# A change to a kernel

A Trainium2 kernel in raw Bass. Each change is traced through the code before it is run; then its result is given, and at the end why.

## The inputs

From the reference program:

~~~python
kernel_name = 'mk_xattn_ffn_d1_seqx_r8_5c5219'
~~~

The reference program's inputs, by name, type and shape:

~~~text
x: float32 [1, 1024, 128]
ctx_1024: float32 [1, 6404, 128]
mask_BxS2_bf1: bool [1, 6404]
L0_xattn_Wq: float32 [128, 1024]
L0_xattn_Wk: float32 [128, 256]
L0_xattn_Wv: float32 [128, 256]
L0_xattn_Wo: float32 [1024, 128]
L0_xattn_rel_pos_bias: float32 [16, 384]
L0_ffn_weight: float32 [128, 128]
L0_ffn_aux_weight1: float32 [128, 128]
L0_ffn_aux_weight2: float32 [128, 128]
L0_ffn_bias: float32 [128]
~~~

## The kernel

This version passes the check below. Parts that the changes do not touch are left out, as marked.

~~~python
from contextlib import ExitStack
import concourse.bass as bass
from concourse import mybir
ALU = mybir.AluOpType
ACT = mybir.ActivationFunctionType
AX = mybir.AxisListType
F32 = mybir.dt.float32
F32R = mybir.dt.float32r
BF16 = mybir.dt.bfloat16
F16 = mybir.dt.float16
I32 = mybir.dt.int32
U8 = mybir.dt.uint8
P = 128
ROWS = 1024
KEYS = 6404
DM = 128
HEADS = 16
GROUPS = 4
REP = HEADS // GROUPS
D = 64
CLIP = 383
ALL_TILES = -(-KEYS // 256) * 2
KEYS_PAD = ALL_TILES * P
PAD_TILES = ALL_TILES - KEYS // P
TILES = -(-KEYS // P)
# ... lines 26 to 28 left out
SPARE_PARTS = 6
assert TILES * P % SPARE_PARTS == 0 and 2 * SPARE_PARTS <= QUERY_ITEMS
ITEM = 2 * P
CTX_PART = 512
CTX_PARTS = KEYS_PAD // CTX_PART
FILL = 4
SLOTS = 3
# ... lines 36 to 43 left out
HALVES = ROWS // UNIT
BLOCKS = UNIT // P
VCOLS = 2 * D + 1
# ... lines 47 to 53 left out
EPS = 1e-5
# ... lines 55 to 61 left out
A_BUFS = 3
# ... lines 63 to 65 left out
STEPS = HALVES * TILES
assert STEPS % S_BUFS == 0 and STEPS % 2 == 0 and P_BUFS % 2 == 0
LEAST = -3.0e38
LAG = 6
# ... lines 70 to 86 left out
assert all(sorted(tiles) == list(range(TILES)) for tiles in TILE_AT)
# ... lines 88 to 93 left out
def seek_order(u):
# ... lines 95 to 105 left out
    assert not near and not far
    return order, at
SEEK = [seek_order(u) for u in range(HALVES)]
ORDER = [order for order, _ in SEEK]
# ... lines 110 to 123 left out
assert all([ORDER[u][i] for i in FAR[u][:BLOCKS]] == [(r, FIRST_PIECE) for r in range(BLOCKS)] for u in range(HALVES))
# ... lines 125 to 127 left out
TABLE = max([t * P + u * UNIT + UNIT for u in range(HALVES) for t in BAND[u]]
            + [ORDER[u][i][1] * PIECE + ORDER[u][i][0] * P + u * UNIT + PIECE for u in range(HALVES) for i in NEAR[u]])
SHIFT = 17
# ... lines 131 to 135 left out
TURN = TILES - SHIFT
assert STEPS % 2 == 0 and TURN % 2 == 0
# ... lines 138 to 140 left out
POOL_STEPS = list(POOL_AT.values())
assert len(set(POOL_STEPS)) == len(POOL_STEPS)
LOW = []
for _s in range(0, STEPS, 2):
    LOW += [(_s, 1), (_s + 1, 1)] if _s in POOL_STEPS else [(_s, 2)]
LOW_DVE = [f for f, n in LOW if f not in POOL_STEPS]
LOW_AT, POOL_AFTER = {}, {}
for _f, _n in LOW:
    if _f not in POOL_STEPS:
# ... lines 150 to 155 stand in the diff
        scr = {"k": nc.dram_tensor("k_scr", [2, GROUPS * D, KEYS_PAD], F16, kind="Internal").ap(),
               "q": nc.dram_tensor("q_scr", [2, HEADS * D, ROWS], F16, kind="Internal").ap(),
               "bias": nc.dram_tensor("bias_scr", [HEADS, TABLE + P], F32, kind="Internal").ap(),
               "v": nc.dram_tensor("v_scr", [GROUPS, P, ALL_TILES * VCOLS], F16, kind="Internal").ap()}
# ... lines 160 to 169 stand in the diff
        self.hilo = ctx.enter_context(nc.sbuf_tensor("k_hilo", [P, kcols], F16))
        self.high = ctx.enter_context(nc.sbuf_tensor("k_high", [P, kcols], F16))
        self.seek = ctx.enter_context(nc.sbuf_tensor("k_seek", [P, kcols], F16))
        self.s_seek = [ctx.enter_context(nc.semaphore(f"a_ks{c}")) for c in range(LOADS)]
        self.s_scores = [ctx.enter_context(nc.semaphore(f"a_k{c}")) for c in range(LOADS)]
    def cols(self, c):
        return slice(c * LOAD, min((c + 1) * LOAD, TILES * P))
    def load_seek(self, sp, scr, g, c):
        sp.dma_start(self.seek[0:D, self.cols(c)], scr["k"][0, bass.ds(g * D, D), self.cols(c)]
                     ).then_inc(self.s_seek[c], 16)
    def load_scores(self, sp, scr, g, c):
        for part, to in enumerate((self.hilo[0:D, self.cols(c)], self.hilo[D:P, self.cols(c)])):
            sp.dma_start(to, scr["k"][part, bass.ds(g * D, D), self.cols(c)]
                         ).then_inc(self.s_scores[c], 16)
        sp.dma_start(self.high[0:D, self.cols(c)], scr["k"][0, bass.ds(g * D, D), self.cols(c)]
                     ).then_inc(self.s_scores[c], 16)
def layer_norm(dve, act, x, xc, sq, st, s_dve, s_act, base_dve, base_act, factor, role):
    mean, var, sd, rs = (st[:, i, :] for i in range(4))
    wide = x.shape
    if role == "act":
        act.wait_ge(s_dve, base_dve + 6)
        act.activation(sd, var, ACT.Sqrt).then_inc(s_act, 1)
        return
    dve.tensor_reduce(mean, x, AX.X, ALU.add).then_inc(s_dve, 1)
    dve.wait_ge(s_dve, base_dve + 1)
    dve.tensor_scalar(mean, mean, -1.0 / DM, None, ALU.mult).then_inc(s_dve, 1)
    dve.wait_ge(s_dve, base_dve + 2)
    dve.tensor_tensor(xc, x, mean.unsqueeze(2).to_broadcast(wide), ALU.add).then_inc(s_dve, 1)
    dve.wait_ge(s_dve, base_dve + 3)
    dve.tensor_tensor(sq, xc, xc, ALU.mult).then_inc(s_dve, 1)
    dve.wait_ge(s_dve, base_dve + 4)
    dve.tensor_reduce(var, sq, AX.X, ALU.add).then_inc(s_dve, 1)
    dve.wait_ge(s_dve, base_dve + 5)
    dve.tensor_scalar(var, var, 1.0 / DM, EPS, ALU.mult, ALU.add).then_inc(s_dve, 1)
    dve.wait_ge(s_act, base_act + 1)
    dve.reciprocal(rs, sd).then_inc(s_dve, 1)
    dve.wait_ge(s_dve, base_dve + 7)
    dve.tensor_scalar(rs, rs, factor, None, ALU.mult).then_inc(s_dve, 1)
    dve.wait_ge(s_dve, base_dve + 8)
    dve.tensor_tensor(xc, xc, rs.unsqueeze(2).to_broadcast(wide), ALU.mult).then_inc(s_dve, 1)
def project(nc, ins, scr, v_scale, keys):
    with ExitStack() as ctx:
        def sb(name, shape, dt):
            return ctx.enter_context(nc.sbuf_tensor(name, shape, dt))
        def sem(name):
            return ctx.enter_context(nc.semaphore(name))
        x = sb("x", [P, ROWS // P, DM], F32)
        xc = sb("xc", [P, ROWS // P, DM], F32)
        sq = sb("sq", [P, ROWS // P, DM], F32)
        st = sb("st", [P, 4, ROWS // P], F32)
        xT = sb("xT", [DM, ROWS], F32)
        ident = sb("ident", [P, P], F32)
        wk = sb("wk", [DM, GROUPS * D], F32)
        wv = sb("wv", [DM, GROUPS * D], F32)
        wq = sb("wq", [DM, HEADS * D], F32)
        cos_q = sb("cos_q", [P, ROWS // P, D], F32)
        sin_q = sb("sin_q", [P, ROWS // P, D], F32)
# ... lines 227 to 231 left out
        ctxT = sb("ctxT", [DM, KEYS_PAD], F32)
# ... lines 233 to 246 left out
        prod = ctx.enter_context(nc.psum_tensor("prod", [P, 2, 512], F32))
        turned = ctx.enter_context(nc.psum_tensor("turned", [P, 2, 512], F32))
        mask_row = sb("mask_row", [P, TILES * P], U8)
        row_const = sb("p_row_const", [P, 3], F32)
        v_ps = ctx.enter_context(nc.psum_tensor("v_ps", [P, 2, 512], F32))
# ... lines 252 to 254 left out
        s_w = sem("p_w")
# ... lines 256 to 259 left out
        s_ln = sem("p_ln")
        s_sqrt = sem("p_sqrt")
# ... lines 262 to 277 left out
        s_out = [sem(f"p_out{i}") for i in range(SLOTS)]
# ... lines 279 to 283 left out
        bias = sb("p_bias", [HEADS, TABLE + P], F32)
# ... lines 285 to 290 left out
        def after(eng, sem_, value):
            if value > 0:
                eng.wait_ge(sem_, value)
# ... lines 294 to 324 left out
        def _(sp):
            def load_context(c):
                cols = slice(c * CTX_PART, (c + 1) * CTX_PART)
                sp.dma_start(ctxT[:, cols], ins["ctxT"][:, cols]).then_inc(s_ctx[c], 16)
            def load_tables(i):
                tiles = TABLE_TILES[i]
                sp.dma_start(cos_k[:, tiles, :], ins["cos_k"][:, tiles, :]).then_inc(s_tab[i], 16)
                sp.dma_start(sin_k[:, tiles, :], ins["sin_k"][:, tiles, :]).then_inc(s_tab[i], 16)
            def store(f, dst, width):
                for part in range(2):
                    src = parts[:, f % SLOTS, part, :].rearrange("p (a n) -> p a n", a=dst(part).shape[1])
                    sp.dma_start(dst(part), src[:, :, 0:width]).then_inc(s_out[f % SLOTS], 16)
            def store_values(i):
                sp.wait_ge(s_vl, 2 * i + 2)
                sp.wait_ge(s_ones, 2 if i == KEY_ITEMS // 2 - 1 else 1)
                cols = slice(i * 4 * VCOLS, (i + 1) * 4 * VCOLS)
# ... lines 341 to 356 left out
            sp.dma_start(x[:, :, :], ins["x"]).then_inc(s_x, 16)
            sp.dma_start(ident[:, :], ins["ident"]).then_inc(s_x, 16)
            sp.dma_start(wk[:, :], ins["wk"]).then_inc(s_w, 16)
            sp.dma_start(wv[:, :], ins["wv"]).then_inc(s_w, 16)
            sp.dma_start(wq[:, :], ins["wq"]).then_inc(s_w, 16)
            sp.dma_start(mask_in[:, :], ins["mask_col"]).then_inc(s_mask, 16)
# ... lines 363 to 369 left out
            sp.dma_start(bias[:, :], ins["bias_ext"]).then_inc(s_bias, 16)
            sp.dma_start(row_const[:, :], ins["row_const"]).then_inc(s_spare, 16)
            sp.dma_start(mask_row[D:P, :], ins["mask_row"][:, 0:TILES * P].to_broadcast([D, TILES * P])
                         ).then_inc(s_spare, 16)
            sp.dma_start(cos_q[:, :, :], ins["cos_q"]).then_inc(s_late, 16)
            sp.dma_start(sin_q[:, :, :], ins["sin_q"]).then_inc(s_late, 16)
            sp.dma_start(valid[:, :], ins["valid"]).then_inc(s_late, 16)
# ... lines 377 to 380 left out
            for slot in range(SLOTS):
                sp.wait_ge(s_out[slot], 32 * len(range(slot, KEY_FILLS, SLOTS)))
            sp.wait_ge(s_rel, 2)
            sp.dma_start(scr["bias"], bias[:, :]).then_inc(s_bout, 16)
            with_values(queries, 0, None, values)
            sp.wait_ge(s_bout, 16)
            for slot in range(SLOTS):
                sp.wait_ge(s_out[slot], 32 * len(range(slot, fill_of(KEY_ITEMS + QUERY_ITEMS - 1) + 1, SLOTS)))
                sp.wait_ge(s_vout[slot], 16 * len(range(slot, KEY_ITEMS // 2, SLOTS)))
        @block.tensor
        def _(pe):
            def project_keys(n):
                pe.wait_ge(s_ctx[n * ITEM // CTX_PART], 16)
                after(pe, s_terms, n - 1)
                for t in range(2):
                    mm = pe.matmul(prod[:, n % 2, t * 256:(t + 1) * 256], ctxT[:, n * ITEM + t * P:n * ITEM + (t + 1) * P],
                                   wk[:, :], start=True, stop=True)
                mm.then_inc(s_proj, 1)
            def transpose_keys(n):
                pe.wait_ge(s_rot, n + 1)
                after(pe, s_lo, n - 1)
                for pair in range(2):
                    for t in range(2):
                        mm = pe.transpose(turned[:, n % 2, (pair * 2 + t) * P:(pair * 2 + t + 1) * P],
                                          rot[:, n % 2, t * 256 + pair * P:t * 256 + (pair + 1) * P],
                                          ident[:, :])
                mm.then_inc(s_turn, 1)
# ... lines 408 to 412 left out
            def transpose_queries(n):
                pe.wait_ge(s_rot, n + 1)
                pe.wait_ge(s_lo, n - 1)
                for pair in range(4):
                    cols = slice(pair * P, (pair + 1) * P)
                    mm = pe.transpose(turned[:, n % 2, cols], rot[:, n % 2, cols], ident[:, :])
                mm.then_inc(s_turn, 1)
            def project_values(v):
# ... lines 421 to 423 left out
                for t in range(2):
                    mm = pe.matmul(v_ps[:, v % 2, t * 256:(t + 1) * 256], ctxT[:, v * ITEM + t * P:v * ITEM + (t + 1) * P],
                                   wv[:, :], start=True, stop=True)
                mm.then_inc(s_v, 1)
            pe.wait_ge(s_w, 48)
# ... lines 429 to 439 left out
            pe.wait_ge(s_ln, 9)
            pe.wait_ge(s_scale, 1)
            for r in range(ROWS // P):
                pe.transpose(x_ps[:, r // 4, r % 4, :], xc[:, r, :], ident[:, :]).then_inc(s_xT, 1)
# ... lines 444 to 446 left out
        def _(dve):
            def terms(n, shape, cos, sin):
# ... lines 449 to 458 left out
                for a, b in ((0, 1), (1, 0)):
                    at = lead + (slice(a * D // 2, (a + 1) * D // 2),)
                    other = lead + (slice(b * D // 2, (b + 1) * D // 2),)
                    mm = dve.tensor_tensor(to[at], src[other], sin[at].to_broadcast(half), ALU.mult)
                mm.then_inc(s_terms, 1)
            def key_terms(n):
                if n * 2 in TABLE_STARTS:
                    dve.wait_ge(s_masked, 2 * TABLE_STARTS.index(n * 2) + 2)
# ... lines 467 to 471 left out
            def low(n):
# ... lines 473 to 475 left out
                dve.scalar_tensor_tensor(out=to[:, 1], in0=turned_of(n), scalar=scale[:, :], in1=to[:, 0],
                                         op0=ALU.mult, op1=ALU.subtract).then_inc(s_lo, 1)
# ... lines 478 to 482 left out
            def scales():
# ... lines 484 to 487 left out
                dve.wait_ge(s_w, 48)
# ... lines 489 to 492 left out
                dve.tensor_reduce(most[:, 3:4], largest[:, :], AX.X, ALU.max).then_inc(s_bnd, 1)
                dve.wait_ge(s_bnd, 4)
                dve.tensor_tensor(weighed[:, 0:1], most[:, 0:1], most[:, 3:4], ALU.mult).then_inc(s_bnd, 1)
                dve.tensor_tensor(weighed[:, 1:2], most[:, 1:2], most[:, 3:4], ALU.mult).then_inc(s_bnd, 1)
                dve.tensor_scalar(weighed[:, 2:3], most[:, 2:3], 1.0, None, ALU.mult).then_inc(s_bnd, 1)
# ... lines 498 to 501 left out
                dve.reciprocal(ratio[:, 0:1], bound[:, 0:1]).then_inc(s_scale, 1)
                dve.wait_ge(s_scale, 2)
                dve.tensor_tensor(ratio[:, 1:2], ratio[:, 0:1], bound[:, 2:3], ALU.mult).then_inc(s_scale, 1)
# ... lines 505 to 511 left out
                dve.reciprocal(ratio[:, 3:4], k_scale[:, :]).then_inc(s_scale, 1)
                dve.wait_ge(s_scale, 6)
                dve.tensor_scalar(q_scale[:, :], ratio[:, 3:4], SCALE, None, ALU.mult).then_inc(s_scale, 1)
# ... lines 515 to 517 left out
                dve.tensor_scalar(power[:, 1:2], power[:, 0:1], 2.0 ** -14, None, ALU.mult).then_inc(s_scale, 1)
                dve.wait_ge(s_scale, 9)
                dve.reciprocal(v_scale[:, :], power[:, 1:2]).then_inc(s_scale, 1)
                dve.wait_ge(s_scale, 10)
                dve.tensor_scalar(wv[:, :], wv[:, :], v_scale[:, :], None, ALU.mult).then_inc(s_wv, 1)
# ... lines 523 to 542 left out
        def _(act):
            def high(n):
# ... lines 545 to 548 left out
                if n % FILL == 0 or n >= KEY_ITEMS and (n - KEY_ITEMS) % FILL == 0:
                    after(act, s_out[f % SLOTS], f // SLOTS * 32)
# ... lines 551 to 559 left out
            def spare_rows(n):
                part = n - KEY_ITEMS
                if part < 2 * SPARE_PARTS:
                    to, cols = (keys.seek, keys.high)[part // SPARE_PARTS], TILES * P // SPARE_PARTS
                    cols = slice(part % SPARE_PARTS * cols, (part % SPARE_PARTS + 1) * cols)
                    act.activation(to[D:P, cols], mask_row[D:P, cols], ACT.Identity, scale=row_const[D:P, 0:1],
                                   bias=row_const[D:P, 1:2])
            def relative_bias():
                act.wait_ge(s_bias, 16)
                act.activation(far[:, :], bias[:, 0:1], ACT.Copy, scale=-SCALE).then_inc(s_rel, 1)
                act.wait_ge(s_rel, 1)
                act.activation(bias[:, :], bias[:, :], ACT.Identity, scale=SCALE, bias=far[:, :]).then_inc(s_rel, 1)
            layer_norm(None, act, x[:, :, :], xc[:, :, :], sq[:, :, :], st, s_ln, s_sqrt, 0, 0, 1.0, "act")
# ... lines 573 to 579 left out
        def _(pool):
            def mask_tables(i):
                tiles = TABLE_TILES[i]
                pool.wait_ge(s_tab[i], 32)
                for tab in (cos_k, sin_k):
                    pool.tensor_tensor(tab[:, tiles, :], tab[:, tiles, :], maskf[:, tiles].unsqueeze(2).to_broadcast(
                        [P, tiles.stop - tiles.start, D]), ALU.mult).then_inc(s_masked, 1)
            def rotate(n):
                pool.wait_ge(s_terms, n + 1)
                after(pool, s_turn, n - 1)
                pool.tensor_tensor(rot[:, n % 2, :], t_cos[:, n % 2, :], t_sin[:, n % 2, :], ALU.add
                                   ).then_inc(s_rot, 1)
            pool.memset(vst[:, :, :, :, ONES], 1.0).then_inc(s_ones, 1)
            pool.wait_ge(s_maskf, 1)
            for n in range(KEY_ITEMS + QUERY_ITEMS):
                for i in MASK_BEFORE.get(n, ()):
                    mask_tables(i)
                rotate(n)
            pool.wait_ge(s_late, 48)
            last = KEY_ITEMS // 2 - 1
            pool.wait_ge(s_vout[last % SLOTS], 16 * (last // SLOTS))
# ... lines 601 to 607 stand in the diff
        def sem(name):
            return ctx.enter_context(nc.semaphore(name))
        k_hilo, k_high, k_seek = keys.hilo, keys.high, keys.seek
        s_ks, s_k = keys.s_seek, keys.s_scores
        values = sb("values", [P, TILES, VCOLS], F16)
        table = sb("table", [P, 2, TABLE], F32)
        q_hihi = sb("q_hihi", [P, HALVES, UNIT], F16)
        q_low = sb("q_low", [P, HALVES, UNIT], F16)
        q_seek = sb("q_seek", [P, HALVES, UNIT], F16)
        prob = sb("prob", [P, P_BUFS, UNIT], F32)
# ... lines 618 to 624 left out
        ident = sb("aident", [P, P], F32)
# ... lines 626 to 630 left out
        s_ps = ctx.enter_context(nc.psum_tensor("s_ps", [P, S_BUFS, 512], F32))
        a_ps = ctx.enter_context(nc.psum_tensor("a_ps", [P, A_BUFS, 512], F32))
        o_ps = ctx.enter_context(nc.psum_tensor("o_ps", [P, 2, 512], F32))
# ... lines 634 to 642 left out
        s_near = sem("a_near")
        s_after = sem("a_after")
        s_row = sem("a_row")
        s_max = sem("a_max")
        s_sc = sem("a_sc")
        s_band = sem("a_band")
        s_exp = sem("a_exp")
        s_lo = sem("a_lo")
        s_plo = sem("a_plo")
# ... lines 652 to 657 stand in the diff
                eng.wait_ge(sem_, value)
        def half_of(s):
            u, place = divmod(s, TILES)
            return u, place, TILE_AT[u][place]
        def ahead(h, s):
            return (h, s + LAG) if s + LAG < STEPS else (h + 1, s + LAG - STEPS)
        def buf(h, s):
            return (h * STEPS + s) % P_BUFS
        def unit(h, u):
            return h * 2 + u
        def read(eng, h, u, i):
            if i in NEAR[u]:
                eng.wait_ge(s_near, h * NEAR_PER_HEAD + u * len(NEAR[0]) + NEAR[u].index(i) + 1)
            else:
                eng.wait_ge(s_copy, h * FAR_PER_HEAD + u * len(FAR[0]) + FAR[u].index(i) + 1)
        def bank(u, i):
# ... lines 674 to 678 left out
        block = ctx.enter_context(nc.Block())
        @block.sync
        def _(sp):
            def load_seek_keys(g, loads, searched=None):
                for c in loads:
                    if searched is not None:
                        sp.wait_ge(s_seek, searched + LOAD_USED[c])
                    keys.load_seek(sp, scr, g, c)
            def load_keys(g, before):
                for c in KEYS_FIRST.values() if before is None else KEYS_ORDER:
                    lo, hi = c * LOAD_TILES, min((c + 1) * LOAD_TILES, TILES)
                    if before is not None:
                        sp.wait_ge(s_sc, before + KEYS_USED[c])
                        keys.load_scores(sp, scr, g, c)
                        sp.wait_ge(s_pv, before + KEYS_USED[c])
                    sp.dma_start(values[:, lo:hi, :],
                                 scr["v"][g, :, lo * VCOLS:hi * VCOLS].rearrange("p (t n) -> p t n", n=VCOLS)
                                 ).then_inc(s_val[c], 16)
            def query(h, part, u):
                return scr["q"][part, bass.ds(h * D, D), u * UNIT:(u + 1) * UNIT]
# ... lines 699 to 707 left out
            def load_table(h, b):
                sp.dma_start(table[:, b, :], sliding(scr["bias"], h)).then_inc(s_tab, 16)
            def load_head(h, new_group):
                sp.wait_ge(s_seek, (h * 2 - 1) * SEEKS)
                load_seek(h, 0)
                sp.wait_ge(s_pv, (h - 1) * STEPS + 1)
# ... lines 714 to 720 left out
                sp.wait_ge(s_sc, h * STEPS - TILES)
                load_query(h, 0)
                if new_group is not None:
                    load_keys(new_group, h * STEPS - TILES)
                sp.wait_ge(s_sc, h * STEPS)
                load_query(h, 1)
            sp.dma_start(row_const[:, :], ins["row_const"]).then_inc(s_c, 16)
            load_seek(0, 0)
            sp.dma_start(ident[:, :], ins["ident"]).then_inc(s_c, 16)
            sp.dma_start(mask_col[:, :], ins["mask_col"]).then_inc(s_c, 16)
            load_table(0, 0)
            load_query(0, 0)
            load_seek(0, 1)
            load_keys(0, None)
# ... lines 735 to 740 stand in the diff
            for j in range(SHIFT):
                seek(0, 0, TILES + j)
                seek(0, 1, j)
        def through_heads(slot):
            for h in range(HEADS):
                for s in range(STEPS):
                    slot(h, s, h + 1 < HEADS or s < TURN)
        def searched(h, s, more):
            x = s + SHIFT
# ... lines 750 to 754 left out
        def _(pe):
            def seek(h, u, j, groups, followed=True):
# ... lines 757 to 759 left out
                for i in SEEK_AT[u].get(j, []):
# ... lines 761 to 769 left out
                    elif i == row_place + 2:
                        pe.wait_ge(s_max, unit(h, u))
# ... lines 772 to 774 left out
                    pe.matmul(a_ps[:, bank(u, i), 0:w], q_seek[:, u, r * P:(r + 1) * P],
                              k_seek[:, c * PIECE:c * PIECE + w], start=True, stop=True).then_inc(s_seek, 1)
                if j == ROW_STEP:
                    pe.wait_ge(s_after, (unit(h, u) + 1) * AFTER_STEPS)
# ... lines 779 to 781 left out
                    for r in range(BLOCKS):
                        mm = pe.matmul(a_ps[:, row_place % A_BUFS, r * P:(r + 1) * P], negmax[:, r, :], ident_h[:, :],
                                       start=True, stop=True)
                    mm.then_inc(s_row, 1)
            def scores(h, s, groups):
                u, place, t = half_of(s)
                if place == 0:
                    pe.wait_ge(s_q[u], (h + 1) * 48)
                    pe.wait_ge(s_max, unit(h, u) + 1)
                if u == 0 and place in KEYS_FIRST:
                    pe.wait_ge(s_k[KEYS_FIRST[place]], groups * 48)
                after(pe, s_exp, h * STEPS + s - S_BUFS + 1)
                cols = slice(t * P, (t + 1) * P)
                pe.matmul(s_ps[:, s % S_BUFS, :], k_hilo[:, cols], q_hihi[:, u, :], start=True, stop=False)
                pe.matmul(s_ps[:, s % S_BUFS, :], k_high[:, cols], q_low[:, u, :], start=False, stop=True
                          ).then_inc(s_sc, 1)
            def products(h, s, groups):
                u, place, t = half_of(s)
                if s in POOL_STEPS:
                    pe.wait_ge(s_plo, h * len(POOL_STEPS) + POOL_STEPS.index(s) + 1)
                elif s in LOW_DVE:
                    pe.wait_ge(s_lo, h * len(LOW_DVE) + LOW_DVE.index(s) + 1)
# ... lines 804 to 807 left out
                for r in range(BLOCKS):
                    rows = slice(r * P, (r + 1) * P)
                    acc = o_ps[:, r // 2, (r % 2) * VCOLS:(r % 2 + 1) * VCOLS]
                    pe.matmul(acc, prob_hi[:, buf(h, s), rows, 1], values[:, t, :],
                              start=(place == 0 and r % 2 == 0), stop=False, skip_group_check=True)
                    mm = pe.matmul(acc[:, D:VCOLS], prob_lo[:, buf(h, s), rows], values[:, t, D:VCOLS],
                                   start=False, stop=(place == TILES - 1), skip_group_check=True)
                mm.then_inc(s_pv, 1)
# ... lines 816 to 828 left out
        def _(act):
            def seek(h, u, j):
                for i in SEEK_AT[u].get(j, []):
# ... lines 832 to 834 left out
                    act.wait_ge(s_seek, unit(h, u) * SEEKS + i + 1)
# ... lines 836 to 845 left out
                    act.activation(to, a_ps[:, bank(u, i), 0:w], ACT.Copy).then_inc(s_copy, 1)
                if j == ROW_STEP + 1:
                    act.wait_ge(s_row, unit(h, u) + 1)
                    act.activation(q_low[D:P, u, :], a_ps[D:P, ROW_PLACE[1 - u] % A_BUFS, :], ACT.Copy).then_inc(s_max, 1)
            def exponentials(h, s):
                u, place, t = half_of(s)
                if IN_BAND[u][place]:
                    act.wait_ge(s_band, h * BAND_PER_HEAD + BAND_STEPS.index(s) + 1)
                else:
                    act.wait_ge(s_sc, h * STEPS + s + 1)
# ... lines 856 to 858 left out
            def take_sums(h, u):
                act.wait_ge(s_pv, h * STEPS + (u + 1) * TILES)
                act.wait_ge(s_osum, unit(h, u) * 2 + 1)
# ... lines 862 to 876 left out
        def _(dve):
            def bias_of(h, first, w):
                return table[:, bass.ds(h % 2, 1), first:first + w].rearrange("p o n -> p (o n)")
            def take_near(h, u, i):
# ... lines 881 to 885 left out
                dve.wait_ge(s_seek, unit(h, u) * SEEKS + i + 1)
# ... lines 887 to 889 left out
            def take_best(h, u, i):
# ... lines 891 to 896 left out
                rows = [ORDER[u][piece][0] for piece in pieces]
                rows = slice(rows[0], rows[-1] + 1, max(rows[-1] - rows[0], 1))
                done = joins_before(h, u) + k
                read(dve, h, u, i)
                after(dve, s_best, done)
                dve.tensor_tensor(best[:, u, rows, 0:w], best[:, u, rows, 0:w], seen[:, done % SEEN_BUFS, 0:len(pieces), 0:w],
                                  ALU.max).then_inc(s_best, 1)
            def after_search(h, u, j):
                n = unit(h, u) * AFTER_STEPS
# ... lines 906 to 915 left out
                if j == TILES + JOIN_LAG:
# ... lines 917 to 919 left out
                    dve.tensor_reduce(near_top[:, u, :, FIRST_PIECE], best[:, u, :, 0:PIECE >> FOLDS], AX.X, ALU.max
                                      ).then_inc(s_after, 1)
                if j == TILES + JOIN_LAG + 1:
                    dve.wait_ge(s_near, h * NEAR_PER_HEAD + (u * len(NEAR[0])) + len(NEAR[u]))
                    dve.wait_ge(s_after, n + FOLDS + 1)
                    dve.tensor_reduce(top[:, 0, :], near_top[:, u, :, :], AX.X, ALU.max).then_inc(s_after, 1)
                    dve.wait_ge(s_after, n + FOLDS + 2)
                    after(dve, s_row, unit(h, u))
                    dve.tensor_scalar(negmax[:, :, ROW_NEGMAX_HI], top[:, 0, :], -PEN, -1.0 / TOP_HI, ALU.max, ALU.mult
                                      ).then_inc(s_after, 1)
                    dve.tensor_scalar(top[:, 1, :], top[:, 0, :], -PEN, -1.0 / TOP_LO, ALU.max, ALU.mult
                                      ).then_inc(s_after, 1)
                    dve.wait_ge(s_after, n + FOLDS + 4)
                    dve.scalar_tensor_tensor(out=negmax[:, :, ROW_NEGMAX_LO], in0=negmax[:, :, ROW_NEGMAX_HI],
                                             scalar=-TOP_HI / TOP_LO, in1=top[:, 1, :],
                                             op0=ALU.mult, op1=ALU.add).then_inc(s_after, 1)
# ... lines 936 to 947 left out
            def near_bias(h, s):
                u, place, t = half_of(s)
                if IN_BAND[u][place]:
                    if s == BAND_STEPS[0]:
                        dve.wait_ge(s_tab, (h + 1) * 16)
                    dve.wait_ge(s_sc, h * STEPS + s + 1)
                    dve.scalar_tensor_tensor(
                        out=s_ps[:, s % S_BUFS, :], in0=bias_of(h, t * P + u * UNIT, UNIT),
                        scalar=keep[:, t:t + 1], in1=s_ps[:, s % S_BUFS, :], op0=ALU.mult, op1=ALU.add
                    ).then_inc(s_band, 1)
            def low_parts(h, x):
                for first in LOW_AT.get(x, []):
                    n = 1 if first + 1 in LOW_DVE or first - 1 in POOL_STEPS else 2
                    bufs = slice(buf(h, first), buf(h, first) + n)
                    dve.wait_ge(s_exp, h * STEPS + first + n)
# ... lines 963 to 968 stand in the diff
                for search in searched(h, s, more):
                    seek_near(*search)
                if within:
                    h2, x = ahead(h, s)
                    if x == 0:
                        low_parts(h2 - 1, STEPS)
                    low_parts(h2, x)
                elif s + LAG == STEPS:
                    low_parts(h, STEPS)
# ... lines 978 to 982 left out
            dve.tensor_copy(ident_h[:, :], ident[:, :]).then_inc(s_set, 1)
            dve.tensor_copy(keep[:, :], mask_col[:, 0:TILES]).then_inc(s_set, 1)
            dve.wait_ge(s_set, 4)
            dve.tensor_scalar(q_seek[D:P, :, :], prob[D:P, 0:HALVES, :], row_const[D:P, 2:3], None, ALU.add
# ... lines 987 to 989 left out
            dve.tensor_scalar(negmax[:, :, ROW_PEN], prob[:, 0, 0:BLOCKS], ROOT_PEN, None, ALU.add).then_inc(s_set, 1)
            dve.wait_ge(s_set, 7)
            first_search(seek)
            for s in range(LAG):
# ... lines 994 to 997 left out
        def _(pool):
            def take_output(h, u):
                pool.wait_ge(s_o, unit(h, u) + 1)
                blocks = slice(u * BLOCKS, (u + 1) * BLOCKS)
                pool.tensor_tensor(attn[:, blocks, bass.ds(h * D, D)], o_sb[:, u, :, 0:D], o_sb[:, u, :, D:2 * D],
                                   ALU.add).then_inc(s_osum, 1)
                pool.tensor_tensor(den[:, blocks, bass.ds(h, 1)], o_sb[:, u, :, ONES:ONES + 1],
                                   v_scale[:, :].unsqueeze(1).to_broadcast([P, BLOCKS, 1]), ALU.mult
                                   ).then_inc(s_osum, 1)
            def low_part(h, s):
                if s in POOL_AT:
                    s = POOL_AT[s]
                    before = POOL_AFTER[s]
                    after(pool, s_lo, h * len(LOW_DVE) + (0 if before is None else LOW_DVE.index(before) + 1))
                    pool.wait_ge(s_exp, h * STEPS + s + 1)
                    pool.tensor_tensor(prob_lo[:, buf(h, s), :], prob[:, buf(h, s), :],
                                       prob_hi[:, buf(h, s), :, 1], ALU.subtract).then_inc(s_plo, 1)
            def slot(h, s, more):
                if s + LAG < STEPS or more:
# ... lines 1017 to 1022 stand in the diff
            for s in range(LAG):
# ... lines 1024 to 1030 stand in the diff
        def sem(name):
# ... lines 1032 to 1097 stand in the diff
                        for q in range(4):
# ... lines 1099 to 1181 stand in the diff
def kernel(x, ctx_1024, mask_BxS2_bf1, L0_xattn_Wq, L0_xattn_Wk, L0_xattn_Wv, L0_xattn_Wo,
           L0_xattn_rel_pos_bias, L0_ffn_weight, L0_ffn_aux_weight1, L0_ffn_aux_weight2, L0_ffn_bias):
    import numpy as np
    import concourse.bacc as bacc
    from concourse.bass_utils import run_bass_kernel_spmd
    f32 = np.float32
    xr = np.asarray(x)[0, ::-1].reshape(ROWS // P, P, DM).transpose(1, 0, 2)
    ctxT = np.zeros((DM, KEYS_PAD), f32)
    ctxT[:, :KEYS] = np.asarray(ctx_1024)[0].T
    mask = np.zeros((KEYS_PAD,), bool)
    mask[:KEYS] = np.asarray(mask_BxS2_bf1)[0]
    mask_col = mask.reshape(-1, P).T
    expo = (np.arange(0, D, 2, dtype=f32) / f32(D)).astype(np.float64)
    inv = (f32(1) / (10000.0 ** expo).astype(f32)).astype(f32)
    inv = np.repeat(inv, 2)[None, :]
    sign = np.where(np.arange(D) < D // 2, -1.0, 1.0).astype(f32)
    def rotary(fn, positions):
        angle = (inv * positions.astype(f32)[:, None]).astype(np.float64)
        return fn(angle).astype(f32).reshape(-1, P, D).transpose(1, 0, 2)
    ext = np.abs(np.arange(TABLE + P) - (ROWS - 1)).clip(0, CLIP)
    bias_ext = np.asarray(L0_xattn_rel_pos_bias)[:, ext]
    row_const = np.zeros((P, 3), f32)
    row_const[ROW_PEN, 0], row_const[ROW_PEN, 1] = ROOT_PEN, -ROOT_PEN
    row_const[[ROW_NEGMAX_HI, ROW_NEGMAX_LO], 1] = TOP_HI, TOP_LO
    row_const[ROW_PEN, 2] = ROOT_PEN
    arrays = {
# ... lines 1208 to 1215 stand in the diff
        "valid": (np.arange(KEYS_PAD).reshape(-1, P).T[:, -PAD_TILES:] < KEYS).astype(f32),
        "ident": np.eye(P, dtype=f32), "row_const": row_const,
    }
    arrays = {"in_" + k: np.ascontiguousarray(v) for k, v in arrays.items()}
    nc = bacc.Bacc("TRN2", target_bir_lowering=False, num_devices=1)
    aps = {k[3:]: nc.dram_tensor(k, v.shape, mybir.dt.from_np(v.dtype), kind="ExternalInput").ap()
           for k, v in arrays.items()}
    aps["out"] = nc.dram_tensor("out", (P, ROWS // P, DM), F32, kind="ExternalOutput").ap()
    build(nc, aps)
    got = run_bass_kernel_spmd(nc, [arrays], core_ids=[0]).results[0]["out"]
    return np.ascontiguousarray(got.transpose(1, 0, 2).reshape(ROWS, DM)[::-1])[None]
~~~

## The check

Each version is built for the chip and then run in the instruction-level simulator with its race detector on. The run must end, and the outputs must be finite and agree with the reference within bounds. A version can fail by a data race, a semaphore race, a deadlock, NaN or inf, wrong values, a read of memory that it has not written, or a refusal by the build. The simulator fills memory that was never written with NaN and refuses most reads of bytes that still belong to an earlier tile.

## Change 1, to the kernel above

~~~diff
--- before.py
+++ after.py
@@ -150,6 +150,8 @@
         LOW_AT.setdefault(_f + _n, []).append(_f)
 for _s, _f in POOL_AT.items():
     POOL_AFTER[_f] = max((f for f, n in LOW if f not in POOL_STEPS and f + n < _s), default=None)
+NORMALISE_AT = [TURN + 8 + 8 * e for e in range(HEADS // 2 - 1)]
+assert NORMALISE_AT[-1] < STEPS - LAG
 def attention(nc, ins, out):
     outer = ExitStack()
     with outer:
@@ -160,10 +162,11 @@
         v_scale = outer.enter_context(nc.sbuf_tensor("v_scale", [P, 1], F32))
         keys = Keys(nc, outer)
         project(nc, ins, scr, v_scale, keys)
+        ending = Ending(nc, outer)
         attn = outer.enter_context(nc.sbuf_tensor("attn", [P, ROWS // P, HEADS * D], F32))
         den = outer.enter_context(nc.sbuf_tensor("den", [P, ROWS // P, HEADS], F32))
-        attend(nc, ins, scr, v_scale, keys, attn, den)
-        finish(nc, ins, attn, den, out)
+        attend(nc, ins, scr, v_scale, keys, ending, attn, den)
+        finish(nc, ending, attn, den, out)
 class Keys:
     def __init__(self, nc, ctx):
         kcols = TILES * P
@@ -601,7 +604,7 @@
             for g in range(GROUPS):
                 mm = pool.tensor_copy(vst[:, last % SLOTS, g, 4 - PAD_TILES:4, ONES], valid[:, :])
             mm.then_inc(s_ones, 1)
-def attend(nc, ins, scr, v_scale, keys, attn, den):
+def attend(nc, ins, scr, v_scale, keys, ending, attn, den):
     with ExitStack() as ctx:
         def sb(name, shape, dt):
             return ctx.enter_context(nc.sbuf_tensor(name, shape, dt))
@@ -652,6 +655,8 @@
         s_pv = sem("a_pv")
         s_o = sem("a_o")
         s_osum = sem("a_osum")
+        s_recip = sem("a_recip")
+        s_norm = sem("a_norm")
         prob_hi = prob[:, :, :].bitcast(BF16).rearrange("p s (n two) -> p s n two", two=2)
         def after(eng, sem_, value):
             if value > 0:
@@ -735,6 +740,7 @@
             load_query(0, 1)
             for h in range(1, HEADS):
                 load_head(h, h // REP if h % REP == 0 else None)
+            ending.load(sp, ins)
         def first_search(seek):
             for j in range(TILES):
                 seek(0, 0, j)
@@ -963,6 +969,9 @@
                     dve.tensor_tensor(prob_lo[:, bufs, :], prob[:, bufs, :], prob_hi[:, bufs, :, 1],
                                       ALU.subtract).then_inc(s_lo, 1)
             def slot(h, s, more):
+                if h == HEADS - 1 and s == TURN + 4:
+                    dve.wait_ge(s_osum, unit(h - 1, 0) * 2 + 1)
+                    dve.reciprocal(den[:, :, 0:HEADS - 2], den[:, :, 0:HEADS - 2]).then_inc(s_recip, 1)
                 within = s + LAG < STEPS or more
                 if within:
                     near_bias(*ahead(h, s))
@@ -1017,6 +1026,9 @@
                     low_part(*ahead(h, s))
                 if s == TILES + 3:
                     take_output(h, 0)
+                if h == HEADS - 1 and s in NORMALISE_AT:
+                    pool.wait_ge(s_recip, 1)
+                    normalise(pool, attn, den, NORMALISE_AT.index(s), s_norm)
                 if s == 3 and h > 0:
                     take_output(h - 1, 1)
             pool.memset(den[:, :, :], 0.0).then_inc(s_osum, 1)
@@ -1024,7 +1036,27 @@
                 low_part(0, s)
             through_heads(slot)
             take_output(HEADS - 1, 1)
-def finish(nc, ins, attn, den, out):
+class Ending:
+    def __init__(self, nc, ctx):
+        def sb(name, shape):
+            return ctx.enter_context(nc.sbuf_tensor(name, shape, F32))
+        self.x = sb("fx", [P, ROWS // P, DM])
+        self.ident = sb("fident", [P, P])
+        self.wo = sb("wo", [P, HEADS * D // P, DM])
+        self.w = sb("w", [DM, 3, DM])
+        self.bias = sb("bias", [P, DM])
+        self.s_in = ctx.enter_context(nc.semaphore("f_in"))
+    def load(self, sp, ins):
+        sp.dma_start(self.ident[:, :], ins["ident"]).then_inc(self.s_in, 16)
+        sp.dma_start(self.wo[:, :, :], ins["wo"]).then_inc(self.s_in, 16)
+        sp.dma_start(self.w[:, :, :], ins["w"]).then_inc(self.s_in, 16)
+        sp.dma_start(self.x[:, :, :], ins["x"]).then_inc(self.s_in, 16)
+        sp.dma_start(self.bias[:, :], ins["bias"].to_broadcast([P, DM])).then_inc(self.s_in, 16)
+def normalise(eng, attn, den, e, done):
+    cols = attn[:, :, e * P:(e + 1) * P].rearrange("p r (h n) -> p r h n", h=2)
+    eng.tensor_tensor(cols, cols, den[:, :, 2 * e:2 * e + 2].unsqueeze(3).to_broadcast([P, ROWS // P, 2, D]),
+                      ALU.mult).then_inc(done, 1)
+def finish(nc, ending, attn, den, out):
     with ExitStack() as ctx:
         def sb(name, shape, dt):
             return ctx.enter_context(nc.sbuf_tensor(name, shape, dt))
@@ -1032,66 +1064,64 @@
             return ctx.enter_context(nc.semaphore(name))
         NB = ROWS // P
         NE = HEADS * D // P
-        x = sb("fx", [P, NB, DM], F32)
+        x, ident, wo, w, bias, s_in = ending.x, ending.ident, ending.wo, ending.w, ending.bias, ending.s_in
         x1 = sb("x1", [P, NB, DM], F32)
         xc = sb("fxc", [P, NB, DM], F32)
         sq = sb("fsq", [P, NB, DM], F32)
         st = sb("fst", [P, 4, NB], F32)
         res = sb("res", [P, NB, DM], F32)
-        ident = sb("fident", [P, P], F32)
-        wo = sb("wo", [P, NE, DM], F32)
-        w = sb("w", [DM, 3, DM], F32)
-        bias = sb("bias", [DM, 1], F32)
         attnT = sb("attnT", [P, 2, ROWS], F32)
-        hT = sb("hT", [DM, 5, ROWS], F32)
+        hT = sb("hT", [DM, ROWS], F32)
+        y = sb("fy", [P, NB, DM], F32)
+        w_tail = sb("w_tail", [DM, DM], F32)
+        w_all = sb("w_all", [DM, DM], F32)
         tr = ctx.enter_context(nc.psum_tensor("tr", [P, 4, 512], F32))
         acc = ctx.enter_context(nc.psum_tensor("acc", [P, 2, 512], F32))
-        s_in = sem("f_in")
+        w_ps = ctx.enter_context(nc.psum_tensor("w_ps", [P, 2, P], F32))
         s_den = sem("f_den")
         s_norm = sem("f_norm")
-        s_norm2 = sem("f_norm2")
         s_tr = sem("f_tr")
         s_ev = sem("f_ev")
         s_ev2 = sem("f_ev2")
         s_acc = sem("f_acc")
-        s_t = sem("f_t")
+        s_w = sem("f_w")
+        s_wc = sem("f_wc")
+        s_x1 = sem("f_x1")
+        s_ln = sem("f_ln")
+        s_xc = sem("f_xc")
+        s_sq = sem("f_sq")
+        s_sqrt = sem("f_sqrt")
+        s_hT = [sem("f_hT0"), sem("f_hT1")]
+        s_z = sem("f_z")
+        s_pre = sem("f_pre")
         s_y = sem("f_y")
-        s_mm = sem("f_mm")
-        s_ln = sem("f_ln")
-        s_sqrt = sem("f_sqrt")
-        s_x1 = sem("f_x1")
         s_res = sem("f_res")
         s_out = sem("f_out")
+        mean, var, sd, rs = (st[:, i, :] for i in range(4))
+        def rows(half):
+            return slice(half * 4, half * 4 + 4)
+        def blocks(bank):
+            return bank.rearrange("p (q n) -> p q n", n=P)
         block = ctx.enter_context(nc.Block())
-        def tr_bank(i):
-            return tr[:, i % 4, :]
-        def normalise(eng, e, done):
-            cols = attn[:, :, e * P:(e + 1) * P].rearrange("p r (h n) -> p r h n", h=2)
-            eng.tensor_tensor(cols, cols, den[:, :, 2 * e:2 * e + 2].unsqueeze(3).to_broadcast([P, NB, 2, D]),
-                              ALU.mult).then_inc(done, 1)
         @block.gpsimd
         def _(pool):
-            pool.wait_ge(s_den, 1)
-            for e in range(1, NE, 2):
-                normalise(pool, e, s_norm2)
+            for half in range(2):
+                pool.wait_ge(s_xc, half + 1)
+                pool.tensor_tensor(sq[:, rows(half), :], xc[:, rows(half), :], xc[:, rows(half), :], ALU.mult
+                                   ).then_inc(s_sq, 1)
         @block.sync
         def _(sp):
-            sp.dma_start(ident[:, :], ins["ident"]).then_inc(s_in, 16)
-            sp.dma_start(wo[:, :, :], ins["wo"]).then_inc(s_in, 16)
-            sp.dma_start(x[:, :, :], ins["x"]).then_inc(s_in, 16)
-            sp.dma_start(w[:, :, :], ins["w"]).then_inc(s_in, 16)
-            sp.dma_start(bias[:, :], ins["bias"]).then_inc(s_in, 16)
             for half in range(2):
                 sp.wait_ge(s_res, half + 1)
-                sp.dma_start(out[:, half * 4:(half + 1) * 4, :], res[:, half * 4:(half + 1) * 4, :]
-                             ).then_inc(s_out, 16)
+                sp.dma_start(out[:, rows(half), :], res[:, rows(half), :]).then_inc(s_out, 16)
             sp.wait_ge(s_out, 32)
         @block.tensor
         def _(pe):
             pe.wait_ge(s_in, 80)
             for e in range(NE + 1):
                 if e < NE:
-                    pe.wait_ge((s_norm, s_norm2)[e % 2], e // 2 + 1)
+                    if e == NE - 1:
+                        pe.wait_ge(s_norm, 1)
                     for half in range(2):
                         if e >= 2:
                             pe.wait_ge(s_ev if half == 0 else s_ev2, e - 1)
@@ -1099,83 +1129,95 @@
                             mm = pe.transpose(tr[:, (2 * e + half) % 4, q * P:(q + 1) * P],
                                               attn[:, half * 4 + q, e * P:(e + 1) * P], ident[:, :])
                         mm.then_inc(s_tr, 1)
+                if e == 0:
+                    pe.matmul(w_ps[:, 0, :], w[:, 1, :], w[:, 2, :], start=True, stop=True).then_inc(s_w, 1)
+                if e == 2:
+                    pe.wait_ge(s_wc, 1)
+                    pe.matmul(w_ps[:, 1, :], w[:, 0, :], w_tail[:, :], start=True, stop=True).then_inc(s_w, 1)
                 if e >= 1:
                     pe.wait_ge(s_ev, e)
                     pe.wait_ge(s_ev2, e)
                     for half in range(2):
-                        mm = pe.matmul(acc[:, half, :], wo[:, e - 1, :],
-                                       attnT[:, (e - 1) % 2, half * 512:(half + 1) * 512],
-                                       start=(e == 1), stop=(e == NE))
-                    mm.then_inc(s_acc, 1)
+                        for q in range(4):
+                            mm = pe.matmul(acc[:, half, q * P:(q + 1) * P],
+                                           attnT[:, (e - 1) % 2, (half * 4 + q) * P:(half * 4 + q + 1) * P],
+                                           wo[:, e - 1, :], start=(e == 1 and q == 0), stop=(e == NE),
+                                           skip_group_check=True)
+                        mm.then_inc(s_acc, 1)
             for half in range(2):
-                pe.wait_ge(s_t, half + 1)
+                pe.wait_ge(s_xc, half + 1)
                 for q in range(4):
-                    mm = pe.transpose(tr[:, half, q * P:(q + 1) * P],
-                                      hT[:, 0, (half * 4 + q) * P:(half * 4 + q + 1) * P], ident[:, :])
+                    mm = pe.transpose(tr[:, half, q * P:(q + 1) * P], xc[:, half * 4 + q, :], ident[:, :])
                 mm.then_inc(s_tr, 1)
-            pe.wait_ge(s_ln, 9)
+            pe.wait_ge(s_wc, 2)
             for half in range(2):
+                pe.wait_ge(s_hT[half], 1)
                 for q in range(4):
-                    mm = pe.transpose(tr[:, 2 + half, q * P:(q + 1) * P], xc[:, half * 4 + q, :], ident[:, :])
-                mm.then_inc(s_tr, 1)
-            for i in range(3):
-                for half in range(2):
-                    pe.wait_ge(s_t, 2 + 2 * i + half + 1)
-                    pe.matmul(acc[:, half, :], w[:, i, :], hT[:, 1 + i, half * 512:(half + 1) * 512],
-                              start=True, stop=True).then_inc(s_mm, 1)
-            for half in range(2):
-                pe.wait_ge(s_y, half + 1)
-                for q in range(4):
-                    mm = pe.transpose(tr[:, half, q * P:(q + 1) * P],
-                                      hT[:, 4, (half * 4 + q) * P:(half * 4 + q + 1) * P], ident[:, :])
-                mm.then_inc(s_tr, 1)
+                    mm = pe.matmul(tr[:, 2 + half, q * P:(q + 1) * P],
+                                   hT[:, (half * 4 + q) * P:(half * 4 + q + 1) * P], w_all[:, :],
+                                   start=True, stop=True)
+                mm.then_inc(s_z, 1)
         @block.vector
         def _(dve):
-            dve.reciprocal(den[:, :, :], den[:, :, :]).then_inc(s_den, 1)
+            dve.reciprocal(den[:, :, HEADS - 2:HEADS], den[:, :, HEADS - 2:HEADS]).then_inc(s_den, 1)
             dve.wait_ge(s_den, 1)
-            normalise(dve, 0, s_norm)
-            dve.wait_ge(s_in, 80)
+            normalise(dve, attn, den, NE - 1, s_norm)
             for e in range(NE):
-                if e % 2 == 0 and e + 2 < NE:
-                    normalise(dve, e + 2, s_norm)
                 dve.wait_ge(s_tr, 2 * e + 1)
                 if e >= 2:
-                    dve.wait_ge(s_acc, e - 1)
+                    dve.wait_ge(s_acc, 2 * (e - 1))
                 dve.tensor_copy(attnT[:, e % 2, 0:512], tr[:, (2 * e) % 4, :]).then_inc(s_ev, 1)
+            dve.wait_ge(s_in, 80)
             for half in range(2):
-                dve.wait_ge(s_acc, NE)
-                dve.tensor_copy(hT[:, 0, half * 512:(half + 1) * 512], acc[:, half, :]).then_inc(s_t, 1)
+                dve.wait_ge(s_acc, 2 * (NE - 1) + half + 1)
+                dve.tensor_tensor(x1[:, rows(half), :], blocks(acc[:, half, :]), x[:, rows(half), :], ALU.add
+                                  ).then_inc(s_x1, 1)
+                dve.wait_ge(s_x1, half + 1)
+                dve.tensor_reduce(mean[:, rows(half)], x1[:, rows(half), :], AX.X, ALU.add).then_inc(s_ln, 1)
+            dve.wait_ge(s_ln, 2)
+            dve.tensor_scalar(mean, mean, -1.0 / DM, None, ALU.mult).then_inc(s_ln, 1)
+            dve.wait_ge(s_ln, 3)
             for half in range(2):
-                dve.wait_ge(s_tr, 2 * NE + half + 1)
-                rows = slice(half * 4, half * 4 + 4)
-                dve.tensor_tensor(x1[:, rows, :], tr[:, half, :].rearrange("p (q n) -> p q n", q=4), x[:, rows, :],
-                                  ALU.add).then_inc(s_x1, 1)
-            dve.wait_ge(s_x1, 2)
-            layer_norm(dve, None, x1[:, :, :], xc[:, :, :], sq[:, :, :], st, s_ln, s_sqrt, 0, 0, 1.0, "dve")
+                dve.tensor_tensor(xc[:, rows(half), :], x1[:, rows(half), :],
+                                  mean[:, rows(half)].unsqueeze(2).to_broadcast([P, 4, DM]), ALU.add).then_inc(s_xc, 1)
+            dve.wait_ge(s_tr, 2 * NE + 1)
+            dve.tensor_copy(hT[:, 0:512], tr[:, 0, :]).then_inc(s_hT[0], 1)
             for half in range(2):
-                dve.wait_ge(s_tr, 2 * NE + 2 + half + 1)
-                dve.tensor_copy(hT[:, 1, half * 512:(half + 1) * 512], tr[:, 2 + half, :]).then_inc(s_t, 1)
-            for i in range(2):
-                for half in range(2):
-                    dve.wait_ge(s_mm, 2 * i + half + 1)
-                    dve.tensor_copy(hT[:, 2 + i, half * 512:(half + 1) * 512], acc[:, half, :]).then_inc(s_t, 1)
+                dve.wait_ge(s_sq, half + 1)
+                dve.tensor_reduce(var[:, rows(half)], sq[:, rows(half), :], AX.X, ALU.add).then_inc(s_ln, 1)
+            dve.wait_ge(s_ln, 5)
+            dve.tensor_scalar(var, var, 1.0 / DM, EPS, ALU.mult, ALU.add).then_inc(s_ln, 1)
+            dve.wait_ge(s_sqrt, 1)
+            dve.reciprocal(rs, sd).then_inc(s_ln, 1)
+            dve.wait_ge(s_ln, 7)
             for half in range(2):
-                dve.wait_ge(s_tr, 2 * NE + 4 + half + 1)
-                rows = slice(half * 4, half * 4 + 4)
-                dve.tensor_tensor(res[:, rows, :], tr[:, half, :].rearrange("p (q n) -> p q n", q=4),
-                                  x1[:, rows, :], ALU.add).then_inc(s_res, 1)
+                dve.wait_ge(s_z, half + 1)
+                for q in range(4):
+                    r = half * 4 + q
+                    mm = dve.scalar_tensor_tensor(out=y[:, r, :], in0=tr[:, 2 + half, q * P:(q + 1) * P],
+                                                  scalar=st[:, 3, r:r + 1], in1=bias[:, :], op0=ALU.mult, op1=ALU.add)
+                mm.then_inc(s_pre, 1)
+            for half in range(2):
+                dve.wait_ge(s_y, half + 1)
+                dve.tensor_tensor(res[:, rows(half), :], y[:, rows(half), :], x1[:, rows(half), :], ALU.add
+                                  ).then_inc(s_res, 1)
         @block.scalar
         def _(act):
             for e in range(NE):
                 act.wait_ge(s_tr, 2 * e + 2)
                 if e >= 2:
-                    act.wait_ge(s_acc, e - 1)
+                    act.wait_ge(s_acc, 2 * (e - 1))
                 act.copy(attnT[:, e % 2, 512:1024], tr[:, (2 * e + 1) % 4, :]).then_inc(s_ev2, 1)
-            layer_norm(None, act, x1[:, :, :], xc[:, :, :], sq[:, :, :], st, s_ln, s_sqrt, 0, 0, 1.0, "act")
+                if e in (0, 2):
+                    act.wait_ge(s_w, e // 2 + 1)
+                    act.copy((w_tail, w_all)[e // 2][:, :], w_ps[:, e // 2, :]).then_inc(s_wc, 1)
+            act.wait_ge(s_tr, 2 * NE + 2)
+            act.copy(hT[:, 512:1024], tr[:, 1, :]).then_inc(s_hT[1], 1)
+            act.wait_ge(s_ln, 6)
+            act.activation(sd, var, ACT.Sqrt).then_inc(s_sqrt, 1)
             for half in range(2):
-                act.wait_ge(s_mm, 4 + half + 1)
-                act.activation(hT[:, 4, half * 512:(half + 1) * 512], acc[:, half, :], ACT.Tanh,
-                               bias=bias[:, 0:1]).then_inc(s_y, 1)
+                act.wait_ge(s_pre, half + 1)
+                act.activation(y[:, rows(half), :], y[:, rows(half), :], ACT.Tanh).then_inc(s_y, 1)
 def build(nc, aps):
     ins = dict(aps)
     attention(nc, ins, aps["out"])
@@ -1208,8 +1250,9 @@
         "x": xr, "ctxT": ctxT, "mask_row": mask[None, :], "mask_col": mask_col,
         "wq": np.asarray(L0_xattn_Wq), "wk": np.asarray(L0_xattn_Wk), "wv": np.asarray(L0_xattn_Wv),
         "wo": np.asarray(L0_xattn_Wo).reshape(-1, P, DM).transpose(1, 0, 2),
-        "w": np.stack([np.asarray(a) for a in (L0_ffn_weight, L0_ffn_aux_weight1, L0_ffn_aux_weight2)], axis=1),
-        "bias": np.asarray(L0_ffn_bias)[:, None],
+        "w": np.stack([np.asarray(L0_ffn_weight).T, np.asarray(L0_ffn_aux_weight1).T, np.asarray(L0_ffn_aux_weight2)],
+                      axis=1),
+        "bias": np.asarray(L0_ffn_bias)[None, :],
         "bias_ext": bias_ext,
         "cos_k": rotary(np.cos, np.arange(KEYS_PAD)), "sin_k": sign * rotary(np.sin, np.arange(KEYS_PAD)),
         "cos_q": rotary(np.cos, np.arange(ROWS)[::-1]), "sin_q": sign * rotary(np.sin, np.arange(ROWS)[::-1]),
~~~

### Trace

1. The hunks in order.
- Constants: `NORMALISE_AT`, seven slots, with an assert.
- `attention`: an outer `Ending` is made after `project`; `attend` and `finish` change signature.
- `attend`: semaphores `a_recip` and `a_norm`; SP appends `ending.load`; DVE's `slot` inverts `den[:, :, 0:14]`; Pool's `slot` normalises attn columns.
- `Ending`: buffers fx, fident, wo, w, bias, semaphore `f_in`. `normalise` moves to module level.
- `finish`: output projection in row layout, folded weights, row scale after the FFN, new semaphores, PSUM `w_ps`.
- `kernel`: `w` holds two transposes; bias becomes a row.

2. Constants. TILES = ceil(6404/128) = 51, HALVES = 2 (`unit` is `h * 2 + u`), STEPS = 102, TURN = 51 − 17 = 34. `NORMALISE_AT` is 42, 50, ..., 90, and 90 < 96. Indices e = 0..6 cover heads 0..13.

3. Does the early reciprocal see finished denominators? At h = 15, s = 38, DVE waits `s_osum` for 28·2+1 = 57. Pool's memset gives 1 and each `take_output` gives 2, so 57 means units 0..27, which is heads 0..13: exactly columns 0:14. Could unit 28 supply part of the 57? Its `take_output` waits on `s_o`, raised after ACT's `take_sums`, which itself waits `act.wait_ge(s_osum, unit(h, u) * 2 + 1)`, again 57 for unit 28. So no later increment stands in.

4. The `take_output` calls of heads 14 and 15 write columns 14 and 15 of den, while DVE inverts columns 0:14. These are different bytes.

5. Pool's normalise waits `s_recip` ≥ 1, which follows DVE's wait on 57. That transitively orders Pool's own writes of attn for heads 0..13 before the in-place multiply, so the Trainium skill's warning about consecutive Pool instructions on different Q7 cores does not apply; the partitions are also the same. e = 6 takes columns 768:896 (heads 12, 13) and den 12:14. Heads 14 and 15 stay out of reach.

6. Can Pool's wait close a cycle? Pool at slot 42 has already issued its low parts for slots up to 42, each reaching LAG ahead. DVE's reciprocal opens slot 38, so it needs only what slots up to 37 need, plus `s_osum` from head 13. Nothing there depends on Pool past slot 42. The ring does not form.

7. `ending.load` issues five DMAs, 80 on `f_in`. The buffers are outer and allocated after `project` has ended, so nothing in `attend` shares those bytes. PE waits 80 before reading ident, wo and w; DVE waits 80 before x and bias. ACT reads only PSUM copies and y. Semaphores of `Keys` already cross from project to attend in the same manner (`load_keys(0, None)` does not load scores, yet `scores` waits on `s_k`).

8. Space. Ending is 4096 + 512 + 4096 + 1536 + 512 = 10752 bytes per partition, now live beside attend. Keys are 39168, attn 32768, den 512, values 13158; what TABLE is computed from, P_BUFS and several buffers are in left-out lines, so the total cannot be formed. PSUM in finish: tr 4, acc 2, w_ps 1024 bytes (one bank) makes 7 of 8.

9. Pool's results reach finish's PE with no semaphore naming `a_norm`. What orders attn columns 0:896 is the end of attend's Block, the same boundary that orders `take_output(HEADS - 1, 1)` for DVE's den read. The printed code does not show its body. For e = 7, DVE inverts den 14:16, waits `s_den`, normalises, and PE waits `s_norm` at e = 7.

10. The e loop. Transposes at e write banks (2e, 2e+1)%4 after `s_ev`, `s_ev2` ≥ e−1. The products in iteration e raise `s_acc` by 2, so the total after iteration e is 2e. The attnT slot e%2 was read by iteration e−1, and the evictors wait 2(e−1): at e = 2, 2; at e = 7, 12. The end waits are 15 and 16, and the total is 16. DVE reads acc bank 0 at 15 while PE writes bank 1.

11. Accumulation: `start=(e == 1 and q == 0)`. Does q = 1..3 add onto stale sums? The Trainium skill's PSUM page says the first `first_mm` matmul clears the whole bank's bits in the quadrants written; all 128 rows are written, so q = 1..3 overwrite at e = 1 and add afterwards. The columns are disjoint.

12. `w_ps` has both products in one bank. PE writes the second only after `pe.wait_ge(s_wc, 1)`, i.e. after ACT's copy of the first. At e = 2 PE needs `s_wc` 1, which ACT gives after e = 0 with `s_w` = 1. ACT at e = 2 needs `s_tr` 6 and `s_acc` 2, both issued earlier. Its wait `s_w` ≥ 2 is met because PE issues that product before waiting `s_ev` 2. No circular wait.

13. The maths. The old chain was tanh(h·W0·W1·W2 + b). w[:,1] = W1ᵀ, so lhsT.T @ rhs gives W1·W2; w[:,0] = W0ᵀ gives W0·W1·W2. z = hTᵀ @ w_all has rows on partitions, and the row factor rs commutes past the weights. `scalar_tensor_tensor` computes z·rs + bias with bias replicated over partitions by the DMA. Only rounding order differs.

14. Layer norm: `s_ln` runs 2 (means), 3 (scale), 4 and 5 (var sums), 6 (var), 7 (rs), matching waits 2, 3, 5, ACT's 6 and 7. Pool's sq waits `s_xc` per half; DVE's reduce waits `s_sq`. xc needs both x1 halves, covered by the wait `s_x1` 2.

15. xc transposes use tr banks 0 and 1, last read at e = 6 and released by `s_ev`, `s_ev2` ≥ 8. `s_tr` becomes 17 and 18; DVE takes bank 0, ACT bank 1, with separate `s_hT` semaphores. z goes to banks 2 and 3, used at e = 7 and released by the same waits. Four start=True writes per bank are harmless, as nothing accumulates.

16. The y path: one PSUM input plus SBUF bias and a [P, 1] scalar is legal for VectorE. Four writes, with the increment on the last, follow `terms`' form; ACT waits `s_pre`, DVE waits `s_y`, SP waits `s_res`. ACT's late waits (`s_ln` 6 after its hT copy) depend on DVE's var, which does not need hT half 1.

17. Weighing. No printed line gives a fault. The remaining doubts are the attend space total and the Block boundary. The riskiest new access is the early in-place reciprocal of den, closed by `dve.wait_ge(s_osum, unit(h - 1, 0) * 2 + 1)` and by `pool.wait_ge(s_recip, 1)`. The forecast is a pass.

Verdict before the run: it passes the check (chance of passing: 88 in 100).

### Result

The version passed the check. It also gave the right result on a Trainium2 chip.

## Why change 1 passed

A near version failed with a semaphore race:

~~~text
SemaphoreRace: PE (I-40004) waits for semaphore $212 f_hT >= 1, which can be met by DVE (I-40055) (incremented it to 1) and also by Activation (I-40108) (incremented it to 2): on hardware the wait may pass after either.
~~~

From that version to this one:

~~~diff
--- before.py
+++ after.py
@@ -1092,5 +1092,5 @@
         s_sq = sem("f_sq")
         s_sqrt = sem("f_sqrt")
-        s_hT = sem("f_hT")
+        s_hT = [sem("f_hT0"), sem("f_hT1")]
         s_z = sem("f_z")
         s_pre = sem("f_pre")
@@ -1152,5 +1152,5 @@
             pe.wait_ge(s_wc, 2)
             for half in range(2):
-                pe.wait_ge(s_hT, half + 1)
+                pe.wait_ge(s_hT[half], 1)
                 for q in range(4):
                     mm = pe.matmul(tr[:, 2 + half, q * P:(q + 1) * P],
@@ -1182,5 +1182,5 @@
                                   mean[:, rows(half)].unsqueeze(2).to_broadcast([P, 4, DM]), ALU.add).then_inc(s_xc, 1)
             dve.wait_ge(s_tr, 2 * NE + 1)
-            dve.tensor_copy(hT[:, 0:512], tr[:, 0, :]).then_inc(s_hT, 1)
+            dve.tensor_copy(hT[:, 0:512], tr[:, 0, :]).then_inc(s_hT[0], 1)
             for half in range(2):
                 dve.wait_ge(s_sq, half + 1)
@@ -1213,5 +1213,5 @@
                     act.copy((w_tail, w_all)[e // 2][:, :], w_ps[:, e // 2, :]).then_inc(s_wc, 1)
             act.wait_ge(s_tr, 2 * NE + 2)
-            act.copy(hT[:, 512:1024], tr[:, 1, :]).then_inc(s_hT, 1)
+            act.copy(hT[:, 512:1024], tr[:, 1, :]).then_inc(s_hT[1], 1)
             act.wait_ge(s_ln, 6)
             act.activation(sd, var, ACT.Sqrt).then_inc(s_sqrt, 1)
~~~

The easiest place to break is the hand-over of `hT` to PE, because two engines write it. DVE copies columns 0:512 from `tr[:, 0, :]` after `s_tr` reaches 17. ACT copies columns 512:1024 from `tr[:, 1, :]` after 18. Nothing orders one copy behind the other.

In the near version both copies incremented one `s_hT`, and PE waited `half + 1`. Its first wait, for 1, was meant for DVE's half. The message names the pair: the wait "can be met by DVE (I-40055)" and also by "Activation (I-40108)". Had ACT's copy finished first, PE could have multiplied columns 0:512 before DVE wrote them.

Here `s_hT` is a list. DVE increments `s_hT[0]`, ACT increments `s_hT[1]`, and PE runs `pe.wait_ge(s_hT[half], 1)`, so only the producer of that half can meet each wait.

The deciding rule comes from the message: a wait must not be one that can be met by one engine's increment and also by another's, where the two are unordered and stand for different data. That engines run in parallel and synchronise only through semaphores is stated by the Trainium skill's architecture page. The other split eviction already follows the rule, with `s_ev` for DVE and `s_ev2` for ACT. The early `den` reciprocal is held by its wait for `s_osum` 57, which only Pool's memset of `den` (1) and units 0 to 27 (2 each) can supply.

The trace in hindsight. The forecast was right. Step 15 holds the deciding fact, "with separate `s_hT` semaphores", though in passing: it does not say that a shared count would let ACT's copy meet PE's first wait. Steps 3 to 6, 10 to 14 and 16 close other hand-overs soundly.

On recount, a sentence of step 7 is false: it says that ACT reads only PSUM copies and `y`, but `act.activation(sd, var, ACT.Sqrt)` also reads `var`. The point of step 7 stands, because ACT reads no buffer that `ending.load` fills, and step 14 covers the wait for `var`.

Step 8 could not total attend's space because what `TABLE` is computed from, `P_BUFS` and other lines are left out; the accepted build settles that it fits. Step 9 rested on the unprinted end of the Block for Pool's normalised columns; the pass of the race detector settles that for the checker, and the right result on the chip agrees with it.

To carry over. When a buffer's halves are filled by two engines and a third consumes them half by half, check that every increment which a wait does not count is ordered after the wait or after the increments that it counts; without that order, a shared counter that has reached 1 does not tell which half is ready.
